# A change to a kernel

A Trainium2 kernel in raw Bass. Each change is traced through the code before it is run; then its result is given, and at the end why.

## The inputs

The reference program's inputs, by name, type and shape:

~~~text
x: float32 [2, 512, 128]
ctx_1024: float32 [2, 77, 128]
L0_attn_Wq: float32 [128, 128]
L0_attn_bq: float32 [128]
L0_attn_Wk: float32 [128, 128]
L0_attn_bk: float32 [128]
L0_attn_Wv: float32 [128, 128]
L0_attn_bv: float32 [128]
L0_xattn_Wq: float32 [128, 128]
L0_xattn_bq: float32 [128]
L0_xattn_Wk: float32 [128, 128]
L0_xattn_bk: float32 [128]
L0_xattn_Wv: float32 [128, 128]
L0_xattn_bv: float32 [128]
L0_ffn_Ws: float32 [128, 8]
L0_ffn_bs: float32 [8]
L0_ffn_W1: float32 [8, 128, 512]
L0_ffn_b1: float32 [8, 512]
L0_ffn_W2: float32 [8, 512, 128]
L0_ffn_b2: float32 [8, 128]
L1_attn_w_q: float32 [16, 64, 128]
L1_attn_w_k: float32 [16, 64, 128]
L1_attn_w_v: float32 [16, 64, 128]
L1_attn_w_o: float32 [128, 1024]
L1_xattn_Wq: float32 [128, 128]
L1_xattn_bq: float32 [128]
L1_xattn_Wk: float32 [128, 128]
L1_xattn_bk: float32 [128]
L1_xattn_Wv: float32 [128, 128]
L1_xattn_bv: float32 [128]
L1_xattn_Wo: float32 [128, 128]
L1_xattn_bo: float32 [128]
L1_ffn_Wr: float32 [8, 128]
L1_ffn_Wg: float32 [8, 512, 128]
L1_ffn_Wu: float32 [8, 512, 128]
L1_ffn_Wd: float32 [8, 128, 512]
~~~

## The kernel

This version passes the check below. Parts that the changes do not touch are left out, as marked.

~~~python
import concourse.bass as bass
from concourse import mybir
from contextlib import ExitStack
B, S, D, P = 2, 512, 128, 128
TB = S // P
NT = B * TB
NC = 77
E, F, FC = 8, 512, 4
H, DH = 16, 64
NP = H // 2
HX, DX = 16, 8
CAP = B * S // E
# ... lines 13 to 62 left out
def decoder(nc, x_in, ctx_in, a0_wq, a0_bq, a0_wk, a0_bk, a0_wv, a0_bv, x0_wq, x0_bq, x0_wk, x0_bk, x0_wv,
# ... lines 64 to 67 left out
    with ExitStack() as held:
# ... lines 69 to 72 left out
        ps = held.enter_context(nc.psum_tensor("ps", [P, 8, 512], f32))
        def tiles(bank, width=P):
            return ps[:, bank, 0:TB * width].rearrange("p (t n) -> p t n", n=width)
# ... lines 76 to 90 left out
        in_x1 = semaphore("in_x1")
        in_wo = semaphore("in_wo")
        in_wr = semaphore("in_wr")
        in_f0 = [semaphore(f"in_f0{q}") for q in range(2)]
        in_a1 = [semaphore(f"in_a1{q}") for q in range(2)]
        in_f1 = [semaphore(f"in_f1{q}") for q in range(2)]
        y_ps = semaphore("y_ps")
        wT_ps = semaphore("wT_ps")
# ... lines 99 to 107 left out
        qn_ready = semaphore("qn_ready")
        qnT_ps = semaphore("qnT_ps")
        qnT_ready = semaphore("qnT_ready")
        gn_var = semaphore("gn_var")
        gn_rstd = semaphore("gn_rstd")
        gn_ready = semaphore("gn_ready")
        gnT_ps = semaphore("gnT_ps")
        gnT_ready = semaphore("gnT_ready")
        stored = semaphore("stored")
        pool_step = semaphore("pool_step")
        constants = semaphore("constants")
# ... lines 119 to 143 left out
        probT_ready = semaphore("probT_ready")
# ... lines 145 to 150 left out
        kc_ps = semaphore("kc_ps")
        vc_ps = semaphore("vc_ps")
# ... lines 153 to 180 left out
        kc_ready = semaphore("kc_ready")
        kh_ready = semaphore("kh_ready")
        vh_ready = semaphore("vh_ready")
        selTa_ready = semaphore("selTa_ready")
# ... lines 185 to 190 left out
        xnT_ready = semaphore("xnT_ready")
# ... lines 192 to 194 left out
        qx_ready = semaphore("qx_ready")
        pxT_ready = semaphore("pxT_ready")
        selTb_ready = semaphore("selTb_ready")
        h_ready = semaphore("h_ready")
        x1T_ready = semaphore("x1T_ready")
        woT_ready = semaphore("woT_ready")
        wrT_ready = semaphore("wrT_ready")
        wT_ready = semaphore("wT_ready")
# ... lines 203 to 213 left out
        x1T_ps = semaphore("x1T_ps")
        woT_ps = semaphore("woT_ps")
# ... lines 216 to 233 left out
        ident = sb("ident", [P, P])
        ident16 = sb("ident16", [P, P], bf16)
        ones = sb("ones", [P, P])
# ... lines 237 to 242 left out
        head_mask = sb("head_mask", [P, HX])
# ... lines 244 to 246 left out
        x = sb("x", [P, NT, D])
        xn = sb("xn", [P, NT, D])
# ... lines 249 to 253 left out
        VEC = {"a0_bq": 0, "a0_bk": 1, "x0_bq": 2, "x0_bk": 3, "x1_bq": 4, "x1_bk": 5, "b1": 6}
        NV = 6 + E * FC
        vec = sb("vec", [P, NV])
        ROW = {"a0_bv": 0, "x0_bv": P, "x1_bv": 2 * P, "x1_bo": 3 * P, "bs": 4 * P, "b2": 4 * P + E}
# ... lines 258 to 274 left out
        woT = sb("woT", [P, NP, P])
        catT = part(sel_mem, 2 * B * S, NP, 2 * P)
        w_x1T = sb("w_x1T", [P, 4, D])
        kh = sb("kh", [P, B, HX, NC])
        vh = sb("vh", [NC, B, HX, DX + 1])
        qc = sb("qc", [P, S])
        sc = [sb(f"sc{q}", [P, 2, 4, NC]) for q in range(2)]
        wk = [sb(f"wk{q}", [P, 2, 4, NC]) for q in range(2)]
        top = [sb(f"top{q}", [P, 2, 4, 32]) for q in range(2)]
        dif = [part(ex_mem, q * 8 * NC, 2, 4, NC) for q in range(2)]
        pk = [part(ex_mem, (2 + q) * 8 * NC, 2, 4, NC) for q in range(2)]
        pkT = [part(sel_mem, t * S, 4, P)[0:NC] for t in range(2)]
        cx = part(sel_mem, 2 * S, 2, 4, 8 * (DX + 1))
        cinv = sb("cinv", [P, 4, 8])
        cn = part(sel_mem, 2 * S + 64 * (DX + 1), 2, D)
        cnT = sb("cnT", [P, 2 * P])
        wrT = sb("wrT", [P, E])
# ... lines 292 to 305 left out
        row = sb_early("row", [1, 4 * P + E + E * D])
        ctx_sb = sb_early("ctx_sb", [NC, B, D])
        ctxT = sb_early("ctxT", [P, B, NC])
        def bias(name, k=0):
            return vec[:, VEC[name] + k:VEC[name] + k + 1]
        def every_row(name, n, p=P, width=P):
            return bias_rows[0:p, ROW[name]:ROW[name] + width].unsqueeze(1).to_broadcast([p, n, width])
        def bias_row(name, width=P, at=0):
            return row[0:1, ROW[name] + at:ROW[name] + at + width]
        cat_mem = sb_early("cat_mem", [P, (2 * NP + 1) * S])
        w_a0 = sb_early("w_a0", [P, 3, D])
        qT = cat_mem[:, 8 * S:10 * S]
        kT = cat_mem[:, 10 * S:12 * S]
        v = part(cat_mem, 12 * S, NT, D)
        EOFF = [0, 512, 896, 1152]
        ex = ex_mem[:, :].rearrange("p (b n) -> p b n", b=B)
        w_x0 = sb_early("w_x0", [P, 3, D])
        w_x0q = sb_early("w_x0q", [P, 3, D])
        kx = sb_early("kx", [P, B, NC])
        vx = sb_early("vx", [NC, B, D])
        qx = [cat_mem[:, b * S:(b + 1) * S] for b in range(B)]
        sx = [part(cat_mem, (2 + b) * S, TB, NC) for b in range(B)]
        px = [part(cat_mem, (4 + b) * S, TB, NC) for b in range(B)]
        pxT = [part(cat_mem, (6 + b) * S, TB, P)[0:NC] for b in range(B)]
# ... lines 330 to 332 left out
        count = sb_early("count", [P, 8])
# ... lines 334 to 347 left out
        w2 = [part(w12_mem, (2 + q) * F, FC, D) for q in range(2)]
# ... lines 349 to 351 left out
        y = [sb_early(f"y{q}", [CAP, D]) for q in range(2)]
        gated = [part(cat_mem, q * B * S, NT, CAP) for q in range(2)]
        wn = [sb_early(f"wn{q}", [P, 3, D]) for q in range(2)]
        wT = sb_early("wT", [P, 3, NP, P])
        q2 = part(cat_mem, 0, 2, 2 * P)
        k_all = part(cat_mem, S, NP, S)
        v_all = part(cat_mem, (NP + 1) * S, TB, NP, P)
        def qk_place(j):
            q, k = 2 * P * (j % 2), S + j % NP * S + 2 * P * (j // NP % 2)
            return cat_mem[:, q:2 * k - q].rearrange("p (w n) -> p w n", w=2)[:, :, 0:2 * P]
        wo_sb = sb_early("wo_sb", [P, NP, P])
        pr = [part(w12_mem, 2 * s * S, 2, S) for s in range(2)] + [sb_early("pr2", [P, 2, S])]
        prT = [sb_early(f"prT{s}", [P, 2, S]) for s in range(2)]
        prT.append(wo_sb[:, :, :].rearrange("p (h a) n -> p h (a n)", h=2))
        w_x1 = sb_early("w_x1", [P, 4, D])
        kc = sb_early("kc", [P, B, NC])
        wr = sb_early("wr", [E, D])
# ... lines 369 to 372 left out
        fn.append(sb("fn1", [P, 3, FC, P]))
        fT = [sb("fT0", [P, 2, FC, P]), part(sel_mem, 6 * S, 2, FC, P)]
        x_hi.append(sb("x_hi1", [P, S], f32r))
        x_lo.append(sb("x_lo1", [P, S], f32r))
        SCALE0 = float(D) ** -0.5
        SCALEX = float(DX) ** -0.5
# ... lines 379 to 384 stand in the diff
            for b in range(B):
                sp.dma_start(x[:, b * TB:(b + 1) * TB, :], x_in[b].rearrange("(t p) d -> p t d", p=P))\
                  .then_inc(in_tokens[b], 16)
            for name, a in (("a0_bq", a0_bq), ("a0_bk", a0_bk), ("x0_bq", x0_bq), ("x0_bk", x0_bk),
                            ("x1_bq", x1_bq), ("x1_bk", x1_bk)):
                sp.dma_start(vec_rows[VEC[name]:VEC[name] + 1, :], a.rearrange("(a d) -> a d", a=1))\
                  .then_inc(in_vec, 16)
            sp.dma_start(vec_rows[6:NV, :], f0_b1.rearrange("e (c f) -> (e c) f", f=P)).then_inc(in_vec, 16)
            for k, w in enumerate((a0_wq, a0_wk, a0_wv)):
                sp.dma_start(w_a0[:, k, :], w).then_inc(in_a0, 16)
            for name, a in (("a0_bv", a0_bv), ("x0_bv", x0_bv), ("x1_bv", x1_bv), ("x1_bo", x1_bo),
                            ("bs", f0_bs)):
                sp.dma_start(row[0:1, ROW[name]:ROW[name] + a.shape[0]], a.rearrange("(a d) -> a d", a=1))\
                  .then_inc(in_row, 16)
            for k, w in enumerate((x0_wq, x0_wk, x0_wv)):
                sp.dma_start(w_x0[:, k, :], w).then_inc(in_x0, 16)
            sp.dma_start(ctx_sb[:, :, :], ctx_in.rearrange("b n d -> n b d")).then_inc(in_ctx, 16)
            sp.dma_start(row[0:1, ROW["b2"]:ROW["b2"] + E * D], f0_b2.rearrange("(a e) d -> a (e d)", a=1))\
              .then_inc(in_b2, 16)
            sp.dma_start(ws[:, :], f0_ws).then_inc(in_ws, 16)
            for k, w in enumerate((x1_wq, x1_wk, x1_wv, x1_wo)):
                sp.dma_start(w_x1[:, k, :], w).then_inc(in_x1, 16)
            sp.dma_start(wo_sb[:, :, :], a1_wo.rearrange("d (p f) -> d p f", f=P)).then_inc(in_wo, 16)
            sp.dma_start(wr[:, :], f1_wr).then_inc(in_wr, 16)
            def load_f0(e, q):
                sp.dma_start(w1[q][:, :], f0_w1[e, :, :]).then_inc(in_f0[q], 16)
                sp.dma_start(w2[q][:, :, :], f0_w2[e, :, :].rearrange("(c p) d -> p c d", p=P))\
                  .then_inc(in_f0[q], 16)
            wv_ = [w.rearrange("(g t) q d -> g (t q) d", t=2) for w in (a1_wq, a1_wk, a1_wv)]
            def load_a1(p, q):
                for k in range(3):
                    sp.dma_start(wn[q][:, k, :], wv_[k][p, :, :]).then_inc(in_a1[q], 16)
            def load_f1(e, q):
                sp.dma_start(fn[q][:, 0, :, :], f1_wg[e, :, :].rearrange("(c p) d -> p c d", p=P))\
                  .then_inc(in_f1[q], 16)
                sp.dma_start(fn[q][:, 1, :, :], f1_wu[e, :, :].rearrange("(c p) d -> p c d", p=P))\
                  .then_inc(in_f1[q], 16)
                sp.dma_start(fn[q][:, 2, :, :], f1_wd[e, :, :].rearrange("d (c p) -> d c p", p=P))\
                  .then_inc(in_f1[q], 16)
            for q in range(2):
# ... lines 425 to 436 stand in the diff
            for m in range(2, E):
                sp.wait_ge(fT_ps, 3 * (m - 1))
                load_f1(m, m % 2)
            sp.wait_ge(x_sum, summed(E - 1))
            sp.dma_start(out[0].rearrange("(t p) d -> p t d", p=P), x[:, 0:TB, :]).then_inc(stored, 16)
            for k in (2, 3):
                sp.wait_ge(x_sum, summed(E * k - 1))
                sp.dma_start(out[1, 2 * P * (k - 2):2 * P * (k - 1)].rearrange("(t p) d -> p t d", p=P),
                             x[:, 2 * k:2 * k + 2, :]).then_inc(stored, 16)
            sp.wait_ge(stored, 16 * 3)
        @block.gpsimd
        def _(pool):
# ... lines 449 to 459 left out
            for m, value in ((minus_half, -0.5), (ident, 0.0), (ones, 1.0)):
                pool.memset(m[:, :], value).then_inc(pool_step, own.up())
            pool.wait_ge(pool_step, own.now())
            pool.affine_select(out=ident[:, :], in_=ident[:, :], compare_op=ALU.not_equal, fill=1.0, base=0,
                               pattern=[[-1, P]], channel_multiplier=1).then_inc(ident_ready, 1)
            pool.wait_ge(ident_ready, 1)
            pool.tensor_copy(ident16[:, :], ident[:, :]).then_inc(pool_step, own.up())
# ... lines 467 to 472 left out
            pool.memset(vh[:, :, :, :], 1.0).then_inc(pool_step, own.up())
# ... lines 474 to 484 left out
            keep_where(head_mask[:, :], [[-DX, HX]], 0, 1, 0.0)
            pool.affine_select(out=head_mask[:, :], in_=head_mask[:, :], compare_op=ALU.is_ge, fill=0.0,
                               base=DX - 1, pattern=[[DX, HX]], channel_multiplier=-1).then_inc(constants, 1)
            for n in range(2, 6):
                rstd_of(n)
            pool.wait_ge(kc_ready, 1)
            for h in range(HX):
                pool.tensor_scalar(kh[:, :, h, :], kc[:, :, :], head_mask[:, h:h + 1], None, ALU.mult)\
# ... lines 493 to 511 left out
            def shift(n):
# ... lines 513 to 516 left out
                pool.tensor_tensor(dif[q][:, :, :, :], sc[q][:, :, :, :],
                                   top[q][:, :, :, 0:1].to_broadcast([P, 2, 4, NC]), ALU.subtract)\
# ... lines 519 to 584 left out
        def _(dve):
# ... lines 586 to 648 left out
            dve.wait_ge(constants, 1)
# ... lines 650 to 674 left out
            dve.tensor_scalar(kx[:, :, :], ps[:, 7, 0:B * NC].rearrange("p (b n) -> p b n", b=B),
                              bias("x0_bk"), None, ALU.add).then_inc(kvx_ready, 1)
            dve.tensor_tensor(vx[:, :, :], ps[0:NC, 7, 2 * P:2 * P + B * D].rearrange("p (b n) -> p b n", b=B),
                              every_row("x0_bv", B, p=NC), ALU.add).then_inc(kvx_ready, 1)
# ... lines 679 to 681 left out
            def shift0(b):
                dve.wait_ge(sx_ps, b + 1)
                dve.tensor_reduce(xred[:, b, 0, :], tiles(2 + b, NC), X, ALU.max).then_inc(dve_step, own.up())
# ... lines 685 to 734 left out
            dve.wait_ge(probT_ready, 2)
# ... lines 736 to 790 left out
            def evac_selT(e, q):
# ... lines 792 to 794 left out
                dve.tensor_copy(selT[q][:, 0:TB, :], tiles(2)).then_inc(selTa_ready, 1)
            def expert0(e, q, ahead=2):
# ... lines 797 to 801 left out
                dve.tensor_copy(y[q][:, :], ps[:, 5, 0:D]).then_inc(y_ready, 1)
# ... lines 803 to 815 left out
            for b in range(B):
                t = slice(b * TB, (b + 1) * TB)
                dve.tensor_tensor(x[:, t, :], x[:, t, :], tiles(6 + b), ALU.add).then_inc(scat_added, 1)
# ... lines 819 to 832 left out
            def evac_cat(j):
                dve.wait_ge(av_ps, j + 1)
                if j % NP == 0 and j:
                    dve.wait_ge(wo_ps, j // NP)
                dve.tensor_copy(catT[:, j % NP, :], ps[:, 6, 0:2 * P]).then_inc(cat_ready, 1)
# ... lines 838 to 883 left out
            def context_norm(k):
                dve.wait_ge(cx_ready, 4 * (k + 1))
                all_of = cx[:, k % 2, :, :].rearrange("p n (t h d) -> p n t h d", t=2, h=4)
                dve.reciprocal(cinv[:, :, :].rearrange("p n a -> p (n a)"),
                               cx[:, k % 2, :, :].rearrange("p n (a d) -> p (n a) d", d=DX + 1)[:, :, DX])\
                   .then_inc(dve_step, own.up())
                dve.wait_ge(dve_step, own.now())
                for t in range(2):
                    dve.tensor_tensor(cn[:, t, :].rearrange("p (n h d) -> p n h d", h=4, d=DX),
                                      all_of[:, :, t, :, 0:DX],
                                      cinv[:, :, 4 * t:4 * t + 4].unsqueeze(3).to_broadcast([P, 4, 4, DX]),
# ... lines 895 to 906 left out
            for U in range(NU):
                n, r = piece_of(U)
                for j in range(4 * NP - 1):
# ... lines 910 to 936 left out
            evac_cat(4 * NP - 1)
# ... lines 938 to 943 left out
            def gates(i, first, n, bank):
# ... lines 945 to 947 left out
                lgv = ps[:, bank, 0:n * E].rearrange("p (t e) -> p t e", e=E)
# ... lines 949 to 969 left out
                dve.tensor_scalar(rred[:, 1, bt], rred[:, 0, bt], float(2.0 ** -23), None, ALU.add)\
# ... lines 971 to 983 left out
            def combine(m):
# ... lines 985 to 989 left out
                for t in range(n):
                    k = first + t
                    dve.scalar_tensor_tensor(x[:, k, :], tiles(5 + q)[:, t, :], comb[:, k, e:e + 1],
# ... lines 993 to 1024 left out
        def _(act):
            def norm_T(n):
                b = NORMS[n][1]
                act.wait_ge(xnT_ps, n + 1)
                act.activation(xnT[:, b * S:(b + 1) * S], ps[:, NORM_BANK[n], :], ACT.Copy)\
                   .then_inc(xnT_ready, 1)
            for b in range(B):
                norm_T(b)
            act.wait_ge(vec_ready, 1)
            for b in range(B):
                if b:
                    act.wait_ge(rows_ps, 1)
                    act.activation(bias_rows[:, 0:4 * P], ps[:, 3, :], ACT.Copy).then_inc(rows_ready, 1)
                    act.activation(bias_rows[:, 4 * P:4 * P + E], ps[:, 4, 3 * P:3 * P + E], ACT.Copy)\
                       .then_inc(rows_ready, 1)
                act.wait_ge(qkv_ps, 3 * b + 1)
                act.activation(qT[:, b * S:(b + 1) * S], ps[:, 5, :], ACT.Identity, bias=bias("a0_bq"))\
                   .then_inc(q0_ready, 1)
                act.wait_ge(qkv_ps, 3 * b + 2)
                act.activation(kT[:, b * S:(b + 1) * S], ps[:, 6, :], ACT.Identity, bias=bias("a0_bk"))\
                   .then_inc(k_ready, 1)
            for b in range(B):
                act.wait_ge(neg_max_ready, b + 1)
                for i in range(TB):
                    n = S - P * i
                    act.activation(ex[:, b, EOFF[i]:EOFF[i] + n], ps[:, i, 0:n], ACT.Exp, scale=SCALE0,
                                   bias=neg_max[:, b:b + 1], accum_out=sums[:, b, i:i + 1])\
                       .then_inc(ex0_ready, 1)
            def evac_qx(b):
                act.wait_ge(qx_ps, b + 1)
                act.activation(qx[b][:, :], ps[:, b, :], ACT.Identity, bias=bias("x0_bq"))\
                   .then_inc(qx_ready, 1)
            def weights0(b):
                act.wait_ge(sx_ready, b + 1)
                act.activation(px[b][:, :, :], sx[b][:, :, :], ACT.Exp, scale=SCALE0).then_inc(px_ready, 1)
# ... lines 1060 to 1073 stand in the diff
            act.activation(lg[:, :, :], lg[:, :, :], ACT.Exp)\
               .then_inc(elg_ready, 1)
            for k in range(2):
# ... lines 1077 to 1097 stand in the diff
                    act.wait_ge(h_ps, e - 1)
                act.activation(xin[q][:, :], ps[:, q, 0:CAP], ACT.Copy).then_inc(xin_ready, 1)
                act.wait_ge(selT_ps, e + 1)
                if not isinstance(e, int) or e >= 2:
                    act.wait_ge(scat_ps, e - 1)
                act.activation(selT[q][:, TB:NT, :], tiles(3), ACT.Copy).then_inc(selTb_ready, 1)
            def expert0(e, q, more=True):
# ... lines 1105 to 1107 left out
                for c in range(FC):
                    act.activation(hid[q][:, c, :], tiles(4)[:, c, :], ACT.Gelu_apprx_tanh,
                                   bias=vec[:, bass.ds(VEC["b1"] + FC * e + c, 1)]).then_inc(h_ready, 1)
                if more:
                    gathered(e + 1, 1 - q)
            gathered(0, 0)
            for q in range(2):
                expert0(q, q)
            for i in range(1, E // 2 - 1):
                for q in range(2):
# ... lines 1118 to 1129 stand in the diff
                   .then_inc(qk_ready, 1)
            def evac_v(j, bank):
                g, h = j % NP, j // NP % 2
                act.wait_ge(v_ps, j // 2 + 1)
                act.activation(v_all[:, 2 * h:2 * h + 2, g:g + 2, :].rearrange("p t g n -> p t (g n)"),
                               ps[:, bank, :].rearrange("p (t n) -> p t n", t=2), ACT.Copy).then_inc(v_ready, 1)
            def exps(U):
# ... lines 1137 to 1140 left out
                for c, at, i in UNIT[U][1]:
                    for h in range(2):
                        act.activation(pr[U % 3][:, h, at:at + (c + 1) * P], ps[:, 2 * s + h, at:at + (c + 1) * P],
                                       ACT.Exp, bias=nmax[:, i % 8, h:h + 1], accum_out=rsum[:, i % 8, h:h + 1])\
                           .then_inc(ex_ready, 1)
            def evac_pt(U):
                n = width(U)
                act.wait_ge(pt_ps, U + 1)
                act.activation(prT[U % 3][:, :, 0:n], ps[:, 4:6, 0:n], ACT.Copy).then_inc(ptc_ready, 1)
            def norm_two(k, done, ready, source):
                act.wait_ge(done, k + 1)
                act.activation(xnT[:, 2 * P * k:2 * P * (k + 1)], source, ACT.Copy).then_inc(ready, 1)
            def evac_qc(k, source):
                act.wait_ge(qc_ps, k + 1)
                act.activation(qc[:, 2 * P * (k % 2):2 * P * (k % 2 + 1)], source, ACT.Identity, bias=bias("x1_bq"))\
                   .then_inc(qc_ready, 1)
            def evac_cn(k, source):
                act.wait_ge(cnT_ps, k + 1)
                act.activation(cnT[:, 0:2 * P], source, ACT.Copy).then_inc(cnT_ready, 1)
            def scores(n, t, bank):
# ... lines 1161 to 1164 left out
                act.activation(sc[n % 2][:, t, :, :].rearrange("p h n -> p (h n)"), ps[:, bank, 0:4 * NC], ACT.Copy)\
                   .then_inc(half_ready, 1)
            def weights_x(n):
# ... lines 1168 to 1171 left out
                act.activation(pk[q][:, :, :, :], dif[q][:, :, :, :], ACT.Exp, scale=SCALEX)\
                   .then_inc(exc_ready, 1)
            def evac_cx(n, bank):
                act.wait_ge(cx_ps, n + 1)
                if n >= 8:
                    act.wait_ge(cn_ready, 2 * (n // 4 - 1))
                act.activation(cx[:, n // 4 % 2, n % 4, :], ps[:, bank, 0:8 * (DX + 1)], ACT.Copy).then_inc(cx_ready, 1)
            def weights_T(n, t, bank):
                act.wait_ge(pkT_ps, 2 * n + t + 1)
# ... lines 1181 to 1192 stand in the diff
            evac_qk(2, 7)
            exps(1)
            for U in range(NU):
                n, r = piece_of(U)
                spare = ps[:, 7, 0:2 * P]
                for j in range(2, 4 * NP, 2):
                    if U == FIRST[j] - 1:
# ... lines 1200 to 1211 left out
                if r == 1 and n >= 1:
                    weights_T(n - 1, 0, 7)
                if r == 2 and n >= 1:
                    evac_cx(n - 1, 7)
                if U + 2 < NU:
                    exps(U + 2)
                for j in range(3, 4 * NP):
# ... lines 1219 to 1226 stand in the diff
                    scores(0, 0, 7)
                if U == 12:
                    scores(1, 0, 7)
                if U == 28:
                    scores(4, 1, 7)
                if r == 0 and n + 1 in EARLY:
                    scores(n + 1, 1, 7)
                if r == 1 and n >= 1:
                    weights_T(n - 1, 1, 7)
# ... lines 1236 to 1244 left out
            def evac_f(m, k, bank=7):
                act.wait_ge(fT_ps, 3 * m + k + 1)
                if k == 2:
                    act.activation(fd[m][:, :, :], tiles(bank), ACT.Copy).then_inc(fT_ready, 1)
                else:
                    act.activation(fT[m % 2][:, k, :, :], tiles(bank), ACT.Copy).then_inc(fT_ready, 1)
                    act.wait_ge(fT_ready, 3 * m + k + 1)
                    act.activation(w_hi[m][:, k, :, :], fT[m % 2][:, k, :, :], ACT.Copy).then_inc(w_hi_ready, 1)
            def tokens_hi(k, high, first, n):
                act.wait_ge(gnT_ready, k + 1)
                act.activation(high, xnT[:, first:first + n], ACT.Copy).then_inc(x_hi_ready, 1)
# ... lines 1256 to 1267 left out
            for f in range(FC * E + 4 * E):
# ... lines 1269 to 1277 left out
                if r == 1:
                    weights_T(n - 1, 0, 4)
                    weights_T(n - 1, 1, 4)
# ... lines 1281 to 1304 left out
        def _(pe):
            def mm(dst, lhsT, rhs, start=True, stop=True, shared=False):
                return pe.matmul(dst, lhsT, rhs, start=start, stop=stop, skip_group_check=shared)
            def later(e, n):
                return not isinstance(e, int) or e >= n
            def norm_T(n):
                b = NORMS[n][1]
                pe.wait_ge(xn_ready, TB * (n + 1))
                if n and n != 5:
                    pe.wait_ge(xnT_ready, n)
                for t in range(TB):
                    last = pe.transpose(tiles(NORM_BANK[n])[:, t, :], xn[:, b * TB + t, :], ident[:, :])
                last.then_inc(xnT_ps, 1)
# ... lines 1318 to 1321 left out
            def project0(b, k):
# ... lines 1323 to 1326 left out
                else:
                    for t in range(TB):
                        last = mm(tiles(7)[:, t, :], tile(tokens(b), t), w_a0[:, 2, :])
# ... lines 1330 to 1342 left out
            def largest0(b, half):
                if half == 0:
                    pe.wait_ge(mx_ready, b + 1)
                    pe.transpose(ps[0:1, 4, 0:P], mx4[:, b, 4:5], ident[:, :]).then_inc(mxT_ps, 1)
                else:
                    pe.wait_ge(mx1_ready, b + 1)
                    mm(ps[:, 4, P:P + 1], ones[0:1, :], one_row[0:1, 2 + b:3 + b]).then_inc(nmax_ps, 1)
            def sum0(b):
# ... lines 1351 to 1354 left out
                mm(ps[:, 4, 2 * P:2 * P + TB], ones[:, :], sums[:, b, 0:TB]).then_inc(sum_ps, 1)
            def values0(b, query_tiles):
                for j in query_tiles:
                    for i in range(j + 1):
                        at = EOFF[i] + (j - i) * P
                        last = mm(tiles(5 + b)[:, j, :], ex[:, b, at:at + P], v[:, b * TB + i, :],
# ... lines 1361 to 1365 left out
            pe.transpose(ps[:, 0, 0:NV], vec_rows[:, :], ident[0:NV, 0:NV]).then_inc(vec_ps, 1)
            norm_T(0)
            norm_T(1)
# ... lines 1369 to 1373 left out
            mm(ps[:, 3, :], ones[0:1, :], row[0:1, 0:4 * P])
            mm(ps[:, 4, 3 * P:3 * P + E], ones[0:1, :], bias_row("bs", E)).then_inc(rows_ps, 1)
            pe.wait_ge(constants, 1)
# ... lines 1377 to 1385 left out
            for b in range(B):
                pe.transpose(ps[:, 7, b * NC:(b + 1) * NC], ctx_sb[:, b, :], ident[0:NC, 0:NC])
            pe.wait_ge(wmax_ready, 3)
            pe.transpose(ps[0:3, 7, 2 * P:3 * P], wmax[:, 0:3], ident[:, :]).then_inc(ctxT_ps, 1)
# ... lines 1390 to 1392 left out
            mm(ps[:, 7, 0:3], wmax[0:3, 6:7].to_broadcast([3, P]), ident[0:3, 0:3]).then_inc(wmax_ps, 1)
# ... lines 1394 to 1397 left out
            values0(0, (TB - 2,))
            largest0(1, 1)
            sum0(0)
            values0(0, (TB - 1,))
            pe.wait_ge(w_x0q_ready, 3)
            mm(ps[:, 7, 0:B * NC], w_x0q[:, 1, :], ctxT[:, :, :])
# ... lines 1404 to 1416 stand in the diff
                    last = mm(tiles(2 + b, NC)[:, t, :], tile(qx[b], t), kx[:, b, :])
                last.then_inc(sx_ps, 1)
            def weights_T0(b):
                pe.wait_ge(px_ready, b + 1)
                for t in range(TB):
                    last = pe.transpose(tiles(5 + b)[0:NC, t, :], px[b][:, t, :], ident[:, :])
                last.then_inc(pxT_ps, 1)
            def context0(b):
                pe.wait_ge(pxT_ready, b + 1)
# ... lines 1426 to 1440 stand in the diff
            for b in range(B):
                pe.wait_ge(xnT_ready, 5 + b)
                for t in range(b * TB, (b + 1) * TB):
                    last = mm(ps[:, 7, t * E:(t + 1) * E], tile(xnT, t), ws[:, :])
            last.then_inc(lg_ps, 1)
            pe.wait_ge(prob16_ready, 1)
            for t in range(NT):
# ... lines 1448 to 1480 stand in the diff
            pe.wait_ge(picks_ready, 2)
            rk = ps[:, 6, 0:2 * (NT + 1) * E].rearrange("p (a t e) -> p a t e", a=2, t=NT + 1)
            mm(rk, before16[:, :], picks[:, :, :, :])
            for c in range(NT):
                last = mm(rk[:, :, c + 1:, :], ones16[:, :],
                          picks[:, :, c:c + 1, :].to_broadcast([P, 2, NT - c, E]), start=False,
                          shared=True)
            last.then_inc(ranks_ps, 1)
            def scatter(e, q):
                pe.wait_ge(y_ready, e + 1)
                pe.wait_ge(selTa_ready, e + 1)
                pe.wait_ge(selTb_ready, e + 1)
                for t in range(NT):
                    last = mm(tiles(6 + t // TB)[:, t % TB, :], selT[q][:, t, :], y[q][:, :],
                              start=isinstance(e, int) and e == 0 and t % TB == 0, shared=True)
                last.then_inc(scat_ps, 1)
            def gather(e, q):
# ... lines 1498 to 1504 left out
                if later(e, 1):
                    pe.wait_ge(selTa_ready, e)
                    pe.wait_ge(selTb_ready, e)
                for t in range(NT):
                    last = pe.transpose(tiles(2 + t // TB)[:, t % TB, :], gated[q][:, t, :], ident[:, :])
                last.then_inc(selT_ps, 1)
            def expert0(e, q, more=True):
# ... lines 1512 to 1515 left out
                for c in range(FC):
                    last = mm(tiles(4)[:, c, :], tile(w1[q], c), xin[q][:, 0:CAP])
# ... lines 1518 to 1523 left out
                for c in range(FC):
                    mm(ps[:, 5, 0:D], hid[q][:, c, :], w2[q][:, c, :], start=c == 0, stop=False)
                mm(ps[:, 5, 0:D], ones[0:1, :], row[0:1, bass.ds(ROW["b2"] + D * e, D)], start=False)\
                    .then_inc(y_ps, 1)
                if later(e, 1):
                    scatter(e - 1, 1 - q)
# ... lines 1530 to 1535 stand in the diff
            for i in range(1, E // 2 - 1):
                for q in range(2):
                    expert0(2 * i + q, q)
# ... lines 1539 to 1552 stand in the diff
                for signal, count in free:
                    pe.wait_ge(signal, count)
                if j < NP:
                    pe.wait_ge(wT_ready, 2 * j + 2)
                if j == 2 * NP:
                    pe.wait_ge(xnT_ready, 8)
                for w in range(2):
                    last = mm(ps[:, bank, 2 * P * w:2 * P * (w + 1)], wT[:, w, j % NP, :], block_tokens(j // NP))
                last.then_inc(qk_ps, 1)
                return ((qk_ready, j + 1),)
            def project_v(j, bank, weighted):
                if weighted:
                    pe.wait_ge(cat_ready, weighted)
                for t in range(2):
                    last = mm(ps[:, bank, 2 * P * t:2 * P * (t + 1)], tile(block_tokens(j // NP), t),
                              wT[:, 2, j % NP:j % NP + 2, :])
                last.then_inc(v_ps, 1)
            def scores(U):
# ... lines 1571 to 1576 left out
                for c, at, i in units:
                    for h in range(2):
                        r = slice(DH * h, DH * (h + 1))
                        mm(ps[:, 2 * s + h, at:at + (c + 1) * P], q2[r, j % 2, (c % 2) * P:(c % 2 + 1) * P],
                           k_all[r, j % NP, 0:(c + 1) * P], start=at == 0, shared=True)
# ... lines 1582 to 1590 left out
            def turn(U):
# ... lines 1592 to 1594 left out
                for h in range(2):
                    for k in range(width(U) // P):
                        last = pe.transpose(tiles(4 + h)[:, k, :], pr[U % 3][:, h, k * P:(k + 1) * P], ident[:, :])
                last.then_inc(pt_ps, 1)
            def values(j, projected):
# ... lines 1600 to 1604 left out
                for U in units:
                    for c, at, i in UNIT[U][1]:
                        for k in range(c + 1):
                            for h in range(2):
                                last = mm(ps[DH * h:DH * (h + 1), 6, (c % 2) * P:(c % 2 + 1) * P],
                                          v_all[:, k, j % NP, DH * h:DH * (h + 1)],
# ... lines 1611 to 1613 left out
            def project_out(k, out_o, *free):
                for signal, count in free:
                    pe.wait_ge(signal, count)
                pe.wait_ge(cat_ready, NP * (k + 1))
                for t in range(2):
                    for g in range(NP):
                        last = mm(out_o[:, t * P:(t + 1) * P], catT[:, g, t * P:(t + 1) * P], woT[:, g, :],
                                  start=g == 0, stop=g == NP - 1)
                last.then_inc(wo_ps, 1)
                return ((wo_used, k + 1),)
            def norm_two(k, xn_done, done, ready, out_n, *free):
                for signal, count in free:
                    pe.wait_ge(signal, count)
                pe.wait_ge(xn_done, 2 * (k + 1))
                for t in range(2):
                    last = pe.transpose(out_n[:, t * P:(t + 1) * P], xn[:, 2 * k + t, :], ident[:, :])
                last.then_inc(done, 1)
                return ((ready, k + 1),)
            def queries(k, out_q, *free):
                for signal, count in free:
                    pe.wait_ge(signal, count)
                pe.wait_ge(qnT_ready, k + 1)
                mm(out_q, w_x1T[:, 0, :], block_tokens(k)).then_inc(qc_ps, 1)
                return ((qc_ready, k + 1),)
            def scores_x(n, t, bank, *free):
                k = n // 4
                for signal, count in free:
                    pe.wait_ge(signal, count)
                pe.wait_ge(qc_ready, k + 1)
                at = 2 * P * (k % 2) + t * P
                mm(ps[:, bank, 0:4 * NC], qc[:, at:at + P], kh[:, k // 2, 4 * (n % 4):4 * (n % 4) + 4, :])\
                    .then_inc(half_ps, 1)
                return ((half_ready, 2 * n + t + 1),)
            def weights_x(n, t, bank, *free):
                for signal, count in free:
                    pe.wait_ge(signal, count)
                pe.wait_ge(pk_ready, n + 1)
                for h in range(4):
                    last = pe.transpose(tiles(bank)[0:NC, h, :], pk[n % 2][:, t, h, :], ident[:, :])
                last.then_inc(pkT_ps, 1)
                return ((pkT_ready, 2 * n + t + 1),)
            def context(n, bank, *free):
                for signal, count in free:
                    pe.wait_ge(signal, count)
                pe.wait_ge(pkT_ready, 2 * n + 2)
                for t in range(2):
                    for h in range(4):
                        at = (4 * t + h) * (DX + 1)
                        last = mm(ps[:, bank, at:at + DX + 1], pkT[t][:, h, :], vh[:, n // 8, 4 * (n % 4) + h, :])
                last.then_inc(cx_ps, 1)
                return ((cx_ready, n + 1),)
            def context_T(k, out_c, *free):
                for signal, count in free:
                    pe.wait_ge(signal, count)
                pe.wait_ge(cn_ready, 2 * (k + 1))
                for t in range(2):
                    last = pe.transpose(out_c[:, t * P:(t + 1) * P], cn[:, t, :], ident[:, :])
                last.then_inc(cnT_ps, 1)
                return ((cnT_ready, k + 1),)
            def project_context(k, out_c, *free):
                for signal, count in free:
                    pe.wait_ge(signal, count)
                pe.wait_ge(cnT_ready, k + 1)
                for t in range(2):
                    last = mm(out_c[:, t * P:(t + 1) * P], tile(cnT, t), w_x1T[:, 3, :])
# ... lines 1679 to 1697 stand in the diff
            pe.wait_ge(v_ready, 1)
            for U in range(NU):
                n, r = piece_of(U)
                if U + 2 < NU:
                    scores(U + 2)
                for k in range(3):
                    if U == STAGE[k + 1] + 3:
                        seven = queries(k, spare, *seven)
                for j in range(2, 4 * NP, 2):
# ... lines 1707 to 1709 left out
                if U == 12:
                    seven = scores_x(0, 1, 7, *seven)
                if U == 13:
                    seven = scores_x(1, 1, 7, *seven)
                if U == 28:
                    seven = scores_x(4, 0, 7, *seven)
                if r == 0 and n + 1 in EARLY:
                    seven = scores_x(n + 1, 0, 7, *seven)
                if r == 1 and n >= 1:
                    seven = weights_x(n - 1, 0, 7, *seven)
                if r == 2 and n >= 1:
                    seven = context(n - 1, 7, *seven)
                turn(U)
                for j in range(3, 4 * NP):
                    if U == FIRST[j] - 3:
                        seven = project_qk(j, 7, *seven)
                for j in range(1, 4 * NP):
# ... lines 1727 to 1734 stand in the diff
                    norm_T(7)
                    seven = ((xnT_ready, 8),)
                if U == 11:
                    seven = scores_x(0, 0, 7, *seven)
                if U == 12:
                    seven = scores_x(1, 0, 7, *seven)
                if U == 28:
                    seven = scores_x(4, 1, 7, *seven)
                if r == 0 and n + 1 in EARLY:
                    seven = scores_x(n + 1, 1, 7, *seven)
                if r == 1 and n >= 1:
                    seven = weights_x(n - 1, 1, 7, *seven)
                for k in range(3):
                    if U == STAGE[k + 1] + 1:
                        seven = project_out(k, spare, *seven)
                    if U == STAGE[k + 1] + 2:
                        seven = norm_two(k, qn_ready, qnT_ps, qnT_ready, spare, *seven)
                if U == STAGE[3] + 4:
                    seven = context_T(0, spare, *seven)
                if U == STAGE[3] + 5:
                    seven = project_context(0, spare, *seven)
                if U == STAGE[3] + 7:
                    seven = norm_two(0, gn_ready, gnT_ps, gnT_ready, spare, *seven)
            def turn_f(m, k, bank, *free):
                q = m % 2
                for signal, count in free:
                    pe.wait_ge(signal, count)
                if k == 0:
                    pe.wait_ge(in_f1[q], 24 * (m - q) + 48)
                for c in range(FC):
                    last = pe.transpose(tiles(bank)[:, c, :], fn[q][:, k, c, :], ident[:, :])
# ... lines 1766 to 1788 left out
            def down(f):
# ... lines 1790 to 1796 left out
                if f < FC * E:
                    for t in range(TB):
                        last = mm(tiles(5 + q)[:, t, :], tile(hg[f % 2], t), fd[e][:, c, :],
                                  start=c == 0 and t == 0, stop=c == FC - 1, shared=True)
                else:
                    for cc in (2 * c, 2 * c + 1):
                        for t in range(2):
                            last = mm(tiles(5 + q)[:, t, :], tile(hg[f % 2], 2 * (cc % 2) + t), fd[e][:, cc, :],
# ... lines 1805 to 1807 left out
            def route(k, first, n, bank, *free):
                for signal, count in free:
                    pe.wait_ge(signal, count)
                pe.wait_ge(gnT_ready, k + 1)
                for t in range(n):
                    last = mm(ps[:, bank, t * E:(t + 1) * E], tile(xnT, first + t), wrT[:, :])
                last.then_inc(lg_ps, 1)
            values(4 * NP - 1, projected)
# ... lines 1816 to 1820 left out
            seven = project_out(3, ps[:, 7, 0:2 * P], *seven)
# ... lines 1822 to 1825 left out
            route(1, 0, TB, 6, (cat_ready, 4 * NP))
            pe.wait_ge(xo_used, 2)
            out_x = ps[:, 4, 0:2 * P]
            for f in range(FC * E + 4 * E):
# ... lines 1830 to 1833 left out
                if m < E - 1 and c < 3:
                    seven = turn_f(m + 1, c, 7, *seven)
# ... lines 1836 to 1895 left out
~~~

## The check

Each version is built for the chip and then run in the instruction-level simulator with its race detector on. The run must end, and the outputs must be finite and agree with the reference within bounds. A version can fail by a data race, a semaphore race, a deadlock, NaN or inf, wrong values, a read of memory that it has not written, or a refusal by the build. The simulator fills memory that was never written with NaN and refuses most reads of bytes that still belong to an earlier tile.

## Change 1, to the kernel above

~~~diff
--- before.py
+++ after.py
@@ -379,6 +379,7 @@
         SHIFTS = [28, 24, 20, 16, 12, 8, 4, 0]
         block = held.enter_context(nc.Block())
         NORMS = [(s, b) for s in range(4) for b in range(B)]
+        W_BANKS = (0, 2, 3, 2, 3, 2, 3, 2)
         NORM_BANK = [4] * 5 + [6, 4, 7]
         @block.sync
         def _(sp):
@@ -425,12 +426,12 @@
                 load_f0(q, q)
             for q in range(2):
                 load_a1(q, q)
+            for g in range(2, NP):
+                sp.wait_ge(wT_ps, g - 1)
+                load_a1(g, g % 2)
             for e in range(2, E):
                 sp.wait_ge(y_ps, e - 1)
                 load_f0(e, e % 2)
-            for g in range(2, NP):
-                sp.wait_ge(wT_ps, g - 1)
-                load_a1(g, g % 2)
             load_f1(0, 0)
             sp.wait_ge(av_ps, 4 * NP)
             load_f1(1, 1)
@@ -1060,14 +1061,37 @@
             def evac_pxT(b):
                 act.wait_ge(pxT_ps, b + 1)
                 act.activation(pxT[b][:, :, :], tiles(5 + b)[0:NC], ACT.Copy).then_inc(pxT_ready, 1)
+            def evac_wo(half, bank):
+                act.wait_ge(woT_ps, half + 1)
+                act.activation(woT[:, TB * half:TB * (half + 1), :], tiles(bank), ACT.Copy).then_inc(woT_ready, 1)
+            def evac_w(g, bank):
+                act.wait_ge(wT_ps, g + 1)
+                act.activation(wT[:, 0, g, :], ps[:, bank, 0:P], ACT.Copy, scale=float(DH) ** -0.5)\
+                   .then_inc(wT_ready, 1)
+                act.activation(wT[:, 1:3, g, :], ps[:, bank, P:3 * P].rearrange("p (k n) -> p k n", k=2), ACT.Copy)\
+                   .then_inc(wT_ready, 1)
+            act.wait_ge(x1T_ps, 1)
+            act.activation(w_x1T[:, :, :], tiles(2), ACT.Copy).then_inc(x1T_ready, 1)
+            evac_wo(0, 3)
             norm_T(2)
             evac_qx(0)
+            evac_wo(1, 1)
             norm_T(3)
             weights0(0)
+            act.wait_ge(kc_ps, 1)
+            act.activation(wrT[:, :], ps[:, 0, 2 * P:2 * P + E], ACT.Copy).then_inc(wrT_ready, 1)
+            act.activation(kc[:, :, :], ps[:, 0, 0:B * NC].rearrange("p (b n) -> p b n", b=B), ACT.Identity,
+                           bias=bias("x1_bk")).then_inc(kc_ready, 1)
             evac_qx(1)
             evac_pxT(0)
             weights0(1)
             evac_pxT(1)
+            act.wait_ge(vc_ps, 1)
+            act.wait_ge(constants, 1)
+            for b in range(B):
+                act.activation(vh[:, b, :, 0:DX],
+                               ps[0:NC, 1, b * D:(b + 1) * D].rearrange("p (h d) -> p h d", h=HX), ACT.Copy).then_inc(vh_ready, 1)
+            evac_w(0, W_BANKS[0])
             for b in range(B):
                 norm_T(4 + b)
             act.wait_ge(lg_ready, 1)
@@ -1077,21 +1101,8 @@
                 act.wait_ge(probT_ps, k + 1)
                 act.activation(probT[:, k * 512:(k + 1) * 512], ps[:, k, :], ACT.Copy)\
                    .then_inc(probT_ready, 1)
-            act.wait_ge(x1T_ps, 1)
-            act.activation(w_x1T[:, :, :], tiles(2), ACT.Copy).then_inc(x1T_ready, 1)
-            act.wait_ge(woT_ps, 1)
-            act.activation(woT[:, 0:TB, :], tiles(3), ACT.Copy).then_inc(woT_ready, 1)
-            act.wait_ge(woT_ps, 2)
-            act.activation(woT[:, TB:NP, :], tiles(5), ACT.Copy).then_inc(woT_ready, 1)
-            act.wait_ge(kc_ps, 1)
-            act.activation(wrT[:, :], ps[:, 0, 2 * P:2 * P + E], ACT.Copy).then_inc(wrT_ready, 1)
-            act.activation(kc[:, :, :], ps[:, 0, 0:B * NC].rearrange("p (b n) -> p b n", b=B), ACT.Identity,
-                           bias=bias("x1_bk")).then_inc(kc_ready, 1)
-            act.wait_ge(vc_ps, 1)
-            act.wait_ge(constants, 1)
-            for b in range(B):
-                act.activation(vh[:, b, :, 0:DX],
-                               ps[0:NC, 1, b * D:(b + 1) * D].rearrange("p (h d) -> p h d", h=HX), ACT.Copy).then_inc(vh_ready, 1)
+            for g in range(1, NP):
+                evac_w(g, W_BANKS[g])
             def gathered(e, q):
                 act.wait_ge(gather_ps, e + 1)
                 if not isinstance(e, int) or e >= 2:
@@ -1118,12 +1129,6 @@
                     expert0(2 * i + q, q)
             expert0(E - 2, 0)
             expert0(E - 1, 1, more=False)
-            def evac_w(g, bank):
-                act.wait_ge(wT_ps, g + 1)
-                act.activation(wT[:, 0, g, :], ps[:, bank, 0:P], ACT.Copy, scale=float(DH) ** -0.5)\
-                   .then_inc(wT_ready, 1)
-                act.activation(wT[:, 1:3, g, :], ps[:, bank, P:3 * P].rearrange("p (k n) -> p k n", k=2), ACT.Copy)\
-                   .then_inc(wT_ready, 1)
             def evac_qk(j, bank):
                 act.wait_ge(qk_ps, j + 1)
                 act.activation(qk_place(j), ps[:, bank, :].rearrange("p (w n) -> p w n", w=2), ACT.Copy)\
@@ -1181,12 +1186,8 @@
                 if n >= 1:
                     act.wait_ge(cx_ps, n)
                 act.activation(pkT[t][:, :, :], tiles(bank)[0:NC], ACT.Copy).then_inc(pkT_ready, 1)
-            evac_w(0, 0)
-            evac_w(1, 1)
             norm_T(6)
-            evac_w(2, 2)
             evac_qk(0, 5)
-            evac_w(3, 3)
             evac_qk(1, 6)
             evac_v(0, 4)
             exps(0)
@@ -1219,8 +1220,6 @@
                     if U == FIRST[j] - 3:
                         evac_qk(j, 7)
                 evac_pt(U)
-                if U < 4:
-                    evac_w(U + 4, 7)
                 if U == 4:
                     norm_T(7)
                 if U == 11:
@@ -1404,13 +1403,45 @@
             for b in range(B):
                 last = mm(ps[0:NC, 7, 2 * P + b * D:2 * P + (b + 1) * D], ctxT[:, b, :], w_x0q[:, 2, :])
             last.then_inc(kvx_ps, 1)
+            def weights_T(g, bank, *free):
+                for signal, count in free:
+                    pe.wait_ge(signal, count)
+                pe.wait_ge(in_a1[g % 2], 24 * (g - g % 2) + 48)
+                for k in range(3):
+                    last = pe.transpose(tiles(bank)[:, k, :], wn[g % 2][:, k, :], ident[:, :])
+                last.then_inc(wT_ps, 1)
+                return ((wT_ready, 2 * g + 2),)
+            def turn_wo(half, bank, *free):
+                for signal, count in free:
+                    pe.wait_ge(signal, count)
+                pe.wait_ge(in_wo, 16)
+                for p in range(TB * half, TB * (half + 1)):
+                    last = pe.transpose(tiles(bank)[:, p % TB, :], wo_sb[:, p, :], ident[:, :])
+                last.then_inc(woT_ps, 1)
             sum0(1)
             values0(1, range(TB))
+            pe.wait_ge(in_x1, 64)
+            for j in range(4):
+                last = pe.transpose(tiles(2)[:, j, :], w_x1[:, j, :], ident[:, :])
+            last.then_inc(x1T_ps, 1)
+            turn_wo(0, 3)
             pe.wait_ge(sums_read, 2)
             def queries0(b):
-                norm_T(2 + b)
                 pe.wait_ge(xnT_ready, 3 + b)
                 mm(ps[:, b, :], w_x0q[:, 0, :], tokens(b)).then_inc(qx_ps, 1)
+            def keys():
+                pe.wait_ge(in_wr, 16)
+                pe.wait_ge(x1T_ready, 1)
+                pe.wait_ge(qx_ready, 1)
+                pe.transpose(ps[:, 0, 2 * P:2 * P + E], wr[:, :], ident[0:E, 0:E])
+                mm(ps[:, 0, 0:B * NC], w_x1T[:, 1, :], ctxT[:, :, :]).then_inc(kc_ps, 1)
+            def values_x():
+                pe.wait_ge(qx_ready, 2)
+                for b in range(B):
+                    vo = ps[0:NC, 1, b * D:(b + 1) * D]
+                    mm(vo, ctxT[:, b, :], w_x1T[:, 2, :], stop=False)
+                    last = mm(vo, ones[0:1, 0:NC], bias_row("x1_bv"), start=False)
+                last.then_inc(vc_ps, 1)
             def scores_x0(b):
                 pe.wait_ge(qx_ready, b + 1)
                 for t in range(TB):
@@ -1426,15 +1457,24 @@
                 for t in range(TB):
                     last = mm(tiles(2 + b)[:, t, :], pxT[b][:, t, :], vx[:, b, :])
                 last.then_inc(ox_ps, 1)
+            norm_T(2)
             queries0(0)
+            turn_wo(1, 1)
             pe.wait_ge(kvx_ready, 2)
+            pe.wait_ge(x1T_ready, 1)
             scores_x0(0)
+            norm_T(3)
+            keys()
+            pe.wait_ge(woT_ready, 2)
             queries0(1)
             weights_T0(0)
             scores_x0(1)
             context0(0)
             weights_T0(1)
             context0(1)
+            values_x()
+            pe.wait_ge(kc_ready, 1)
+            weights_T(0, W_BANKS[0])
             pe.wait_ge(in_ws, 16)
             for b in range(B):
                 norm_T(4 + b)
@@ -1448,33 +1488,11 @@
                 last = pe.transpose(tiles(t // TB)[:, t % TB, :], prob16[:, t, :], ident[:, :])
                 if t % TB == TB - 1:
                     last.then_inc(probT_ps, 1)
-            def meanwhile(k):
-                if k == 0:
-                    pe.wait_ge(in_x1, 64)
-                    for j in range(4):
-                        last = pe.transpose(tiles(2)[:, j, :], w_x1[:, j, :], ident[:, :])
-                    last.then_inc(x1T_ps, 1)
-                    pe.wait_ge(in_wo, 16)
-                if k in (1, 2):
-                    for p in range((k - 1) * TB, k * TB):
-                        last = pe.transpose(tiles(3 if k == 1 else 5)[:, p % TB, :], wo_sb[:, p, :], ident[:, :])
-                    last.then_inc(woT_ps, 1)
-                if k == 3:
-                    pe.wait_ge(in_wr, 16)
-                    pe.wait_ge(probT_ready, 2)
-                    pe.wait_ge(x1T_ready, 1)
-                    pe.transpose(ps[:, 0, 2 * P:2 * P + E], wr[:, :], ident[0:E, 0:E])
-                    mm(ps[:, 0, 0:B * NC], w_x1T[:, 1, :], ctxT[:, :, :]).then_inc(kc_ps, 1)
-                if k == 4:
-                    for b in range(B):
-                        vo = ps[0:NC, 1, b * D:(b + 1) * D]
-                        mm(vo, ctxT[:, b, :], w_x1T[:, 2, :], stop=False)
-                        last = mm(vo, ones[0:1, 0:NC], bias_row("x1_bv"), start=False)
-                    last.then_inc(vc_ps, 1)
             for k in range(len(SHIFTS)):
                 pe.wait_ge(flag_ready, k + 1)
                 mm(ps[:, 7, 64:65], same_e16[:, :], flag16[:, :]).then_inc(digit_ps, 1)
-                meanwhile(k)
+                if k + 1 < NP:
+                    weights_T(k + 1, W_BANKS[k + 1], (wT_ready, 2 * k), (probT_ready, 2))
             pe.wait_ge(least_ready, 1)
             pe.transpose(ps[:, 7, 0:P], trial[:, 0:1].bitcast(f32).to_broadcast([P, P]), ident[:, :])\
                 .then_inc(least_ps, 1)
@@ -1530,6 +1548,7 @@
             pe.wait_ge(xnT_ready, 6)
             pe.wait_ge(vh_ready, B)
             pe.wait_ge(in_b2, 16)
+            pe.wait_ge(wT_ready, 2 * NP)
             gather(0, 0)
             for q in range(2):
                 expert0(q, q)
@@ -1539,14 +1558,6 @@
             expert0(E - 2, 0)
             expert0(E - 1, 1, more=False)
             scatter(E - 1, 1)
-            def weights_T(g, bank, *free):
-                for signal, count in free:
-                    pe.wait_ge(signal, count)
-                pe.wait_ge(in_a1[g % 2], 24 * (g - g % 2) + 48)
-                for k in range(3):
-                    last = pe.transpose(tiles(bank)[:, k, :], wn[g % 2][:, k, :], ident[:, :])
-                last.then_inc(wT_ps, 1)
-                return ((wT_ready, 2 * g + 2),)
             def block_tokens(k):
                 return xnT[:, 2 * P * k:2 * P * (k + 1)]
             def project_qk(j, bank, *free):
@@ -1679,19 +1690,15 @@
                 last.then_inc(xo_ps, 1)
                 return ((xo_used, k + 1),)
             pe.wait_ge(xin_ready, E)
-            weights_T(0, 0)
-            weights_T(1, 1)
             norm_T(6)
-            weights_T(2, 2, (selTa_ready, E))
             pe.wait_ge(xnT_ready, 7)
             project_qk(0, 5, (y_ready, E))
-            weights_T(3, 3, (selTb_ready, E))
             project_qk(1, 6, (scat_added, 1))
-            pe.wait_ge(wT_ready, 4)
             project_v(0, 4, 0)
             scores(0)
             seven = project_qk(2, 7, (scat_added, 2))
-            pe.wait_ge(wT_ready, 8)
+            pe.wait_ge(selTa_ready, E)
+            pe.wait_ge(selTb_ready, E)
             scores(1)
             spare = ps[:, 7, 0:2 * P]
             projected, weighted = 1, 0
@@ -1727,8 +1734,6 @@
                     if U == FIRST[j]:
                         values(j - 1, projected)
                         weighted = j
-                if U < 4:
-                    seven = weights_T(U + 4, 7, *seven)
                 if U == 4:
                     for signal, count in seven:
                         pe.wait_ge(signal, count)
~~~

### Trace

1. The hunks in diff order.
 - `W_BANKS = (0, 2, 3, 2, 3, 2, 3, 2)` is added.
 - SP: the `load_a1` loop (waits on `wT_ps`) moves ahead of the `load_f0` loop (waits on `y_ps`).
 - ACT: `evac_wo` and `evac_w` move up. The evacuations of x1T (bank 2), wo (banks 3, 1), wr/kc (bank 0), vc (bank 1) and `evac_w(0)` (bank 0) go among the x0 steps, and `evac_w(1..7)` goes after `probT`. The old copies, including those in the U loop, are deleted.
 - PE: `weights_T` and `turn_wo` are defined early. x1T, wo, `keys` and `values_x` replace `meanwhile`. `norm_T` leaves `queries0`. `weights_T(1..7)` sits in the digit loop. A `wT_ready >= 2*NP` wait precedes `gather(0, 0)`. Late calls and their waits go, and `selTa_ready`/`selTb_ready` waits appear before `scores(1)`.

2. SP order and `wn` reuse. For g=2, `sp.wait_ge(wT_ps, 1)` means the transposes of g=0 have read `wn[0]`. At g=4 the wait is 3, so g=2 has been read. At g=7 it is 6, so g=5 has been read. On PE, `24 * (g - g % 2) + 48` gives 48, 48, 96, 96 ... 192, 192, which is three DMAs of 16 per load. Each refill comes only after the preceding wait was met, so no other increment can meet it early. `load_f0(2, 0)` waits `y_ps >= 1`, which lies behind all eight transposes, and those need only `load_a1`. No cycle appears.

3. Does `load_f1(0, 0)` now run too early? Formerly it followed `wT_ps >= 6`, met inside attention. Now it follows `y_ps >= 6`, with experts 6 and 7 still to run. The definition of `fn[0]` is left out. `fn[0]` was already filled during attention, so it is apart from what attention uses, among it the `w12_mem` of `pr`. Whether it shares bytes with an expert-only buffer is not printed. No printed line shows an overlap, so this stays a residual risk.

4. x1T into bank 2 and wo into bank 3. Bank 2 was last read by the `ex` activations (`ps[:, i, 0:n]`, i to 3). PE has just issued `sum0(1)`, which reads `sums[:, 1, 0:TB]`, the accumulators of all four activations of b=1, and `values0(1, ...)`, which reads `ex`. Their waits are in left-out lines, but those operands need them in the passing code too. Banks 0 to 3 are thus free, and bank 1 for `turn_wo(1, 1)` with them.

5. Reuse after those. `scores_x0(0)` writes bank 2 after `x1T_ready >= 1`. `queries0(1)` writes bank 1 and `scores_x0(1)` bank 3, both after `woT_ready >= 2`, which counts both wo evacuations. `keys` writes bank 0 after `qx_ready >= 1`, the evacuation of `queries0(0)`. `values_x` writes bank 1 after `qx_ready >= 2`. Each overwrite has its wait.

6. Is there a cycle between PE and ACT?
 - ACT: x1T, wo0, norm 2, qx0, wo1, norm 3, weights0(0), wr/kc, qx1, pxT0, weights0(1), pxT1, vh, w0, norms 4 and 5.
 - PE: x1T, wo0, norm 2, q0, wo1, scores 0, norm 3, keys, q1, pxT0, scores 1, context 0, pxT1, context 1, values_x, wT0, norms 4 and 5.
 - ACT's `sx_ready >= 1` comes from DVE after `sx_ps` 1, issued ahead of `norm_T(3)` as before. PE's `px_ready` 1 precedes the kc evacuation on ACT. `qx_ready` 2 needs `kc_ps`, which PE has already issued. No crossing is found.

7. `norm_T` counts. `norm_T(2)` wants `xnT_ready >= 2`, and `queries0(0)` wants 3. `norm_T(3)` wants 3, and `queries0(1)` wants 4. Bank 4 is still guarded by `pe.wait_ge(sums_read, 2)`, ahead of `norm_T(2)`. These agree.

8. `vh` now fills earlier. ACT keeps `act.wait_ge(constants, 1)`, and the pool issues the `vh` memset before the increment of `constants`. `bias("x1_bk")` is behind `vec_ready`. `bias_row("x1_bv")` reads a row already used in the bias broadcast `row[0:1, 0:4 * P]`. Every added ACT operand is fp32 PSUM in and SBUF out, legal for that engine.

9. `weights_T(0)` in bank 0 follows `kc_ready >= 1`. wr is evacuated just before kc on ACT, and the Trainium skill states that ScalarE's queue is strict FIFO. Next, the `prob16` transposes overwrite banks 0 and 1 with no named wait on `wT_ready` or `vh_ready`. Could they race with `evac_w(0)` or the vh copies? PE first waits `xnT_ready >= 5`, incremented by the ACT `norm_T(4)` that stands after both in that FIFO. The passing code leans on the same relation: bank 0's kc read ended before `gather` with `vh_ready` as the printed wait. The order holds.

10. Digit loop.
 - k=0: g=1 into bank 2, waits `wT_ready >= 0` and `probT_ready >= 2`. Bank 2's last content was context 0, read by DVE into x before the norms 4 and 5 that PE has consumed.
 - k=1: g=2 into bank 3, likewise context 1, same ordering.
 - k=2: g=3 into bank 2, waits 4, both evacuations of g=0 and g=1.
 - k=6: g=7 into bank 2, waits 12, through g=5, the last user of bank 2.
 - k=7 adds none.
 ACT issues `evac_w(1..7)` after `probT` and before `gathered(0, 0)`, with the same banks. The digit matmul stays in bank 7, so the matmul and ACT reads are in different banks. The Trainium skill's collision rule is per bank and quadrant, so nothing collides.

11. Before the experts, `wT_ready >= 16` is eight blocks times two evacuations, exactly reachable. It frees banks 2 and 3 for `tiles(2 + t // TB)`. It also covers the removed `wT_ready` 4 and 8 waits for `project_v`, `project_qk` and later readers of `wT`.

12. Attention start. The removed `weights_T(2, 2, (selTa_ready, E))` and `weights_T(3, 3, (selTb_ready, E))` carried the frees of banks 2 and 3. `scores(1)` uses s=1, banks 2 and 3, and both waits now stand ahead of it. `scores(0)` uses banks 0 and 1, last read as `xin`, behind `xin_ready >= E`. Bank 4 passes from hidden activations to `norm_T(6)`, then `xnT_ready >= 7` guards `project_v(0, 4, 0)`. `evac_qk(0)` writes `cat_mem` only after `qk_ps`, which follows the last gather on PE.

13. Bank 7. Both sides drop the U<4 steps. `seven` goes from `(qk_ready, 3)` through the remaining steps to `norm_T(7)` at U=4, which still loops over `seven`. ACT's order on bank 7 drops the same four steps. `prT[2]` aliases `wo_sb`, but both wo transposes are now read out far earlier, confirmed by `woT_ready` 2.

14. Weighing. Printed waits close every bank reuse and count. The riskiest new access is the `prob16` transposes over banks 0 and 1, closed by `pe.wait_ge(xnT_ready, 5 + b)` and ScalarE's FIFO. The remaining doubt is the earlier `load_f1(0, 0)` into a buffer whose place is left out. The forecast is a pass.

Verdict before the run: it passes the check (chance of passing: 80 in 100).

### Result

The version passed the check. It also gave the right result on a Trainium2 chip.

## Why change 1 passed

A near version failed with a data race:

~~~text
PsumBankConflict: PSUM bank conflict (core 0): PE WRITE(ps) and the earlier Activation READ(ps) both use PSUM bank 2, partitions 0-31, and nothing orders them: the earlier instruction is Activation instruction #40 and engine PE is only synchronized with Activation instructions through #38.
Prior Instruction I-3947 : ACT Activation out=[dt.float32@wT_set+1152:[[3072, 128], [1024, 2], [1, 128]]] in=[dt.float32@ps_set+1152:[[4096, 128], [1, 256]], 0, 1, 0] func=ActivationFunctionType.Copy  update:S[wT_ready]++1
[cut]
~~~

From that version to this one:

~~~diff
--- before.py
+++ after.py
@@ -1493,5 +1493,5 @@
                 mm(ps[:, 7, 64:65], same_e16[:, :], flag16[:, :]).then_inc(digit_ps, 1)
                 if k + 1 < NP:
-                    weights_T(k + 1, W_BANKS[k + 1], (wT_ready, 2 * max(k - 1, 0)), (probT_ready, 2))
+                    weights_T(k + 1, W_BANKS[k + 1], (wT_ready, 2 * k), (probT_ready, 2))
             pe.wait_ge(least_ready, 1)
             pe.transpose(ps[:, 7, 0:P], trial[:, 0:1].bitcast(f32).to_broadcast([P, P]), ident[:, :])\
@@ -1549,4 +1549,5 @@
             pe.wait_ge(vh_ready, B)
             pe.wait_ge(in_b2, 16)
+            pe.wait_ge(wT_ready, 2 * NP)
             gather(0, 0)
             for q in range(2):
@@ -1691,5 +1692,4 @@
             pe.wait_ge(xin_ready, E)
             norm_T(6)
-            pe.wait_ge(wT_ready, 2 * NP)
             pe.wait_ge(xnT_ready, 7)
             project_qk(0, 5, (y_ready, E))
~~~

The near version broke at bank 2, which every other `weights_T` block shares in the digit loop. `W_BANKS` puts g=1 and g=3 in bank 2, so the k=2 transposes need both g=1 evacuations done. In this version `(wT_ready, 2 * k)` waits for 4: two increments each for g=0 and g=1.

The near version waited `2 * max(k - 1, 0)`, which is 2 at k=2, g=0 only. Its message fits: `wT_set+1152` is 1024 + 128, the second `evac_w(1)` activation, reading from `ps_set+1152`, 128 past the start of bank 2. Counting the printed ACT instructions from 1, the second `probT` copy is #38 and that evacuation is #40. So `(probT_ready, 2)` reached #38 and nothing reached #40. The cut message does not name the PE call, but it is `weights_T(3, 2)`: that is PE's first write to bank 2 after block 1, and the next, `weights_T(5, 2)`, waited for 6 there, which covers #40.

The near version also lacked `pe.wait_ge(wT_ready, 2 * NP)` before `gather(0, 0)`, which writes banks 2 and 3. Whether a left-out wait covered that is not run. The passing version has the line, and 8 × 2 = 16 is reached.

The deciding rule, from the message and the Trainium skill's PSUM page: accesses by two engines to one bank and quadrant must be ordered.

The trace in hindsight. The forecast was right. Step 10 decided it ("k=2: g=3 into bank 2, waits 4"), and step 11 closed the last reuse before the experts; both recount correctly. One step is false. Step 14: "Printed waits close every bank reuse"; the true fact is that step 4's freeing of banks 0 to 3 rests, by its own words, on "left-out lines", and step 10's DVE read of context 0 and 1 is likewise unprinted. Step 1 is loose: `evac_wo` is a new function, and what moved up is the two wo copies that stood inline. Step 8's vh memset is argued from issue order, with the completion wait left out, and step 3's `fn[0]` placement is a guess. The pass settles these doubts for the checker; the chip run gave the right result.

To carry over. When transposes rotate through a few PSUM banks, compute for each trip which earlier block last used the bank, and check that the wait count covers all of that block's evacuations, including the handover to the next phase's user of those banks.
